# A change to a kernel

A Trainium2 kernel in raw Bass. Each change is traced through the code before it is run; then its result is given, and at the end why.

## The inputs

The reference program's inputs, by name, type and shape:

~~~text
x: float32 [16, 112, 256]
cond_1024: float32 [16, 256]
ctx_1024: float32 [16, 375, 256]
L0_xcond_attn1_wq: float32 [256, 1024]
L0_xcond_attn1_wk: float32 [256, 1024]
L0_xcond_attn1_wv: float32 [256, 1024]
L0_xcond_attn1_wo: float32 [1024, 256]
L0_xcond_attn1_bo: float32 [256]
L0_xcond_attn2_wq: float32 [256, 1024]
L0_xcond_attn2_wk: float32 [256, 1024]
L0_xcond_attn2_wv: float32 [256, 1024]
L0_xcond_attn2_wo: float32 [1024, 256]
L0_xcond_attn2_bo: float32 [256]
L0_xcond_ff_w1: float32 [256, 2048]
L0_xcond_ff_b1: float32 [2048]
L0_xcond_ff_w2: float32 [1024, 256]
L0_xcond_ff_b2: float32 [256]
L0_xcond_norm1_w: float32 [256, 512]
L0_xcond_norm1_b: float32 [512]
L0_xcond_norm2_w: float32 [256, 512]
L0_xcond_norm2_b: float32 [512]
L0_xcond_norm3_w: float32 [256, 512]
L0_xcond_norm3_b: float32 [512]
L0_ffn_router_w: float32 [256, 64]
L0_ffn_shared_gate_w: float32 [256, 128]
L0_ffn_shared_up_w: float32 [256, 128]
L0_ffn_shared_down_w: float32 [128, 256]
L0_ffn_expert_gate_k: float32 [64, 256, 128]
L0_ffn_expert_up_k: float32 [64, 256, 128]
L0_ffn_expert_down_k: float32 [64, 128, 256]
L1_xcond_ln1_w: float32 [256]
L1_xcond_ln1_b: float32 [256]
L1_xcond_ln2_w: float32 [256]
L1_xcond_ln2_b: float32 [256]
L1_xcond_Wq: float32 [1024, 256]
L1_xcond_Wkv: float32 [2048, 256]
L1_xcond_Wo: float32 [256, 1024]
L1_ffn_W1: float32 [8, 256, 1024]
L1_ffn_b1: float32 [8, 1024]
L1_ffn_W2: float32 [8, 1024, 256]
L1_ffn_b2: float32 [8, 256]
L1_ffn_Wr: float32 [256, 8]
L1_ffn_br: float32 [8]
~~~

## The kernel

This version passes the check below. Parts that the changes do not touch are left out, as marked.

~~~python
from contextlib import ExitStack
import concourse.bass as bass
from concourse import mybir
F32 = mybir.dt.float32
I32 = mybir.dt.int32
ALU = mybir.AluOpType
ACT = mybir.ActivationFunctionType
AXX = mybir.AxisListType.X
PE, DVE = mybir.EngineType.PE, mybir.EngineType.DVE
B, T, D = 16, 112, 256
S = 375
H, DH = 16, 64
INNER = H * DH
P = 128
DC = D // P
IC = INNER // P
SC = 125
NS = S // SC
KV = S + T
KC = 122
NK = 4
# ... lines 22 to 24 left out
QSCALE = 1.0 / 8.0
TOK = B * T
RSQRT_SEED = float(0x5F3759DF)
class Tally:
# ... lines 29 to 33 left out
    def next(self, n=1):
        self.k += n
        return self.base + self.k
    def now(self):
        return self.base + self.k
# ... lines 39 to 60 left out
    def __init__(self, turn, i, unroll=4):
        self.turn = unroll // 4 * turn + i // 4
# ... lines 63 to 65 left out
def build(nc, a, out, stop=None):
    with ExitStack() as ctx:
# ... lines 68 to 85 left out
        hT1, hT2 = hT[:, 0], hT[:, 1]
        qT1, kT1 = sb("qT1", [P, IC, T]), sb("kT1", [P, IC, T])
        v1 = sb("v1", [P, 1, INNER])
        qT2 = qT1
        kT2 = sb("kT2", [P, IC, KV])
        v2 = sb("v2", [SC, NK, INNER])
# ... lines 92 to 99 left out
        spreadA = mlp[0:T, 1024:2048].rearrange("t (h d) -> t h d", h=H)
# ... lines 101 to 117 left out
        before = sb("before", [P, P])
# ... lines 119 to 132 left out
        hall = v2[0:T].rearrange("t c n -> t (c n)").rearrange("t (b d) -> t b d", b=B)
        flat = kT2[:].rearrange("p c n -> p (c n)")
# ... lines 135 to 184 left out
        UNROLL = 8
# ... lines 186 to 189 left out
        psO = ps("psO", [P, 2, 512])
        def wview(off, c, n):
            return W[:, off:off + c * n].rearrange("p (c n) -> p c n", c=c)
        wq1, wk1, wv1, wq2, wk2, wv2 = (wview(2048 * i, 2, 1024) for i in range(6))
# ... lines 194 to 202 left out
        w_in = {n: sem("w_in_" + n) for n in ("nw", "q1", "k1", "v1", "o1", "k2", "v2", "q2", "o2", "f1", "f2")}
# ... lines 204 to 207 left out
        act_full, act_evac = sem("act_full"), sem("act_evac")
        dve_full, dve_evac = sem("dve_full"), sem("dve_evac")
        scores_ready, max_ready, probs_ready = sem("scores_ready"), sem("max_ready"), sem("probs_ready")
# ... lines 211 to 304 left out
                self.xg_in = [sem(f"xg_in{n}_{i}") for i in range(4)]
                self.ring_in = [sem(f"ring_in{n}_{i}") for i in range(ring)]
                self.y_stored = [sem(f"y_stored{n}_{i}") for i in range(4)]
                if n == 0:
                    self.yk_in = [sem("yk_in")]
        HEADS1 = [[h0 + 2 * i for i in range(4)] for h0 in (0, 1, 8, 9)]
        PAIRS = H // 2
# ... lines 312 to 318 stand in the diff
            return psT[:, i, :] if slot == 2 else psG[:, order[slot][i], :]
        def scores_slot(u):
            return (u // 2 + u % 2) % 3
        def turned_slot(u):
            return (u // 2 + 2 + u % 2) % 3
        def chunks(keys, size):
            return [(k, min(size, keys - k)) for k in range(0, keys, size)]
# ... lines 326 to 337 left out
        def _(sp):
# ... lines 339 to 346 left out
            load(wq1, "q1", "wq1")
            load(wk1, "k1", "wk1")
            load(wv1, "v1", "wv1")
            sp.dma_start(ctxT[:, :, 0:S], a["ctxT"][0].rearrange("(c p) s -> p c s", p=P)).then_inc(ctx_in, 16)
# ... lines 351 to 353 left out
            load(wv2, "v2", "wv2")
# ... lines 355 to 376 left out
            def next_context(b):
                sp.wait_ge(dve_evac, JOBS_BEFORE + DVE_JOBS * b + V2_JOB)
                sp.dma_start(ctxT[:, :, 0:S],
# ... lines 380 to 387 left out
            sp.wait_ge(dve_evac, BLOCK1_JOBS)
# ... lines 389 to 391 left out
            sp.dma_start(ctxr[:], a["ctx"][0].rearrange("(c p) d -> p c d", p=SC)).then_inc(ctxr_in, 16)
            store_rows(B - 1)
            def experts0(l, s):
                sp.wait_ge(s.tables, 1)
                def weights(turn, i, wait):
                    rank = l.R * turn + i
                    if wait:
                        last = sp.value_load(lrow[0:1, bass.ds(rank - l.R, 1)], min_val=0, max_val=l.NBLK)
                        sp.wait_ge(s.y_full, last + 1)
# ... lines 401 to 423 left out
            def experts1(l, s):
# ... lines 425 to 432 left out
                for e in range(4, l.E):
                    last = sp.value_load(lrow[0:1, e - 4:e - 3], min_val=0, max_val=l.NBLK)
                    sp.wait_ge(s.y_done, last + 1)
# ... lines 436 to 446 left out
            def context_of(b):
                sp.wait_ge(lat_ready, b)
                sp.dma_start(ctxr[:], a["ctx"][bass.ds(b, 1)].rearrange("o (c p) d -> p (o c) d", p=SC)).then_inc(ctxr_in, 16)
# ... lines 450 to 468 left out
        def _(pool):
            nc.gpsimd.memset(ident[:], 0.0).then_inc(consts, 1)
            pool.wait_ge(consts, 1)
            nc.gpsimd.affine_select(out=ident[:], in_=ident[:], compare_op=ALU.not_equal, fill=1.0, base=0,
# ... lines 473 to 477 left out
            nc.gpsimd.affine_select(out=before[:], in_=ones[:], compare_op=ALU.is_ge, fill=0.0, base=-1,
                                    pattern=[[1, P]], channel_multiplier=-1).then_inc(consts, 1)
            nc.gpsimd.affine_select(out=upto[:], in_=upto[:], compare_op=ALU.is_ge, fill=0.0, base=0,
# ... lines 481 to 487 left out
            def chain(ins):
                ins.then_inc(pool_step, 1)
                wait_apart(pool, pool_step, step.next())
            def note(ins):
                ins.then_inc(pool_step, 1)
                step.next()
# ... lines 494 to 518 left out
            def context_rows(b, done=None):
                wait_apart(pool, ctx_stats, b + 1)
                inverse_root(nc.gpsimd, chain, cry[:, 0:NS], cmv[:, 0:NS, 1], crt[:, 0:NS], cve[:, 0:NS])
                for c in range(NS):
                    e = nc.gpsimd.tensor_scalar(ctxn[:, c, :], ctxr[:, c, :], cmv[0:SC, c, 0:1], cry[0:SC, c:c + 1],
# ... lines 524 to 537 left out
            def scatters_behind(b, first, n):
                for k in range(n):
                    wait_apart(pool, dve_evac, JOBS_BEFORE + DVE_JOBS * b + SCATTER_JOBS[first + k])
                    scatter_piece(first + k)
# ... lines 542 to 547 left out
            def batch(b, first, last):
                if not first:
                    normalise_tile(b - 1)
                wait_apart(pool, dve_evac, JOBS_BEFORE + DVE_JOBS * b + R1_JOB)
                nc.gpsimd.tensor_tensor(R1b[:], R1[:], rows[:, 1, :], ALU.add).then_inc(r1b_ready, 1)
                if not last:
                    norm1(b + 1)
                if first:
# ... lines 556 to 568 stand in the diff
                        if i == 0:
                            scatter_tile(b - 1)
                        for k in range(4 * i + (i == 0), 4 * i + 4):
                            scatter_piece(k)
                if not first:
                    wait_apart(pool, S0.scat_a, 16 * L0E.K * b)
            batch(0, True, False)
# ... lines 576 to 710 left out
        def _(pe):
# ... lines 712 to 714 left out
            def bank_for_act():
                n = act.next()
                if not (isinstance(n, int) and n <= 2):
                    pe.wait_ge(act_evac, n - 2)
                return psG[:, act.turn, :]
            def bank_for_dve():
                n = dve.next()
                if not (isinstance(n, int) and n <= 2):
                    pe.wait_ge(dve_evac, n - 2)
                return psG[:, 2 + dve.turn, :]
            def evacuated():
                pe.wait_ge(act_evac, act.now())
                pe.wait_ge(dve_evac, dve.now())
            def held(a, d):
                pe.wait_ge(act_evac, act.now() - a)
                pe.wait_ge(dve_evac, dve.now() - d)
                banks = {(act.turn - k) % 2: (act_evac, act.now() - k) for k in range(a)}
                banks.update({2 + (dve.turn - k) % 2: (dve_evac, dve.now() - k) for k in range(d)})
                return banks
            def only_act():
                n = act.next()
                pe.wait_ge(act_evac, n - 1)
                return psG[:, 0, :]
            def only_dve():
                n = dve.next()
                pe.wait_ge(dve_evac, n - 1)
                return psG[:, 2, :]
            def spread_half(spread, g, bank):
                pe.wait_ge(rinv_ready, sums.next())
# ... lines 744 to 748 left out
            def self_scores(g):
                for j in range(4):
                    for i in range(2):
                        mm = nc.tensor.matmul(psG[0:T, 1 + 2 * i, j * T:(j + 1) * T],
                                              qT1[DH * i:DH * i + DH, 4 * g + j, :], kT1[DH * i:DH * i + DH, 4 * g + j, :],
# ... lines 754 to 756 left out
            def self_turn(u):
                pe.wait_ge(probs_ready, unit.now() + u + 1)
                if u >= 2:
                    pe.wait_ge(copied_dve, cd.now() + u - 1)
# ... lines 761 to 764 left out
            def self_outputs(g):
                pe.wait_ge(copied_dve, cd.now() + 2 * g + 2)
                for j in range(4):
                    for i in range(2):
                        h = 8 * g + 2 * j + i
                        mm = nc.tensor.matmul(psO[DH * i:DH * i + DH, g, j * T:(j + 1) * T], v1[0:T, 0, h * DH:(h + 1) * DH],
                                              probsT[0:T, g, i, j * T:(j + 1) * T], start=True, stop=True)
                mm.then_inc(outputs_ready, 1)
            def attention(order, qT, kT, v, keys, size, spread, banks={}, fill=None, late=None):
                ch = chunks(keys, size)
                u0, a0, d0 = unit.now(), ca.now(), cd.now()
                free_for_scores, free_for_outputs = {}, {}
                def scores(u):
# ... lines 778 to 783 left out
                    for i in range(2):
                        if u < 2 and order[slot][i] in banks:
                            pe.wait_ge(*banks[order[slot][i]])
# ... lines 787 to 789 left out
                def turn(u):
                    if u == 0 and "T" in banks:
                        pe.wait_ge(*banks["T"])
# ... lines 793 to 799 left out
                def outputs(u):
# ... lines 801 to 804 left out
                    for c, (k0, kn) in enumerate(ch):
                        for i in range(2):
                            h = 2 * u + i
                            mm = nc.tensor.matmul(psO[DH * i:DH * i + DH, u // 4, (u % 4) * T:(u % 4 + 1) * T],
# ... lines 809 to 813 left out
                for k in range(0, PAIRS, 2):
                    scores(k)
                    scores(k + 1)
                    if k == 0 and late:
                        free_for_scores, free_for_outputs = late()
                    if k:
                        outputs(k - 2)
                        outputs(k - 1)
                    turn(k)
                    turn(k + 1)
                if fill:
                    fill(0)
                outputs(PAIRS - 2)
                outputs(PAIRS - 1)
                for g in range(2):
                    spread_half(spread, g, psT[:, g, :])
                if fill:
                    fill(1)
                unit.next(H)
                ca.next(PAIRS)
                cd.next(PAIRS)
            def project_T(wt, hT, n0, nchunks, bank):
                for j in range(nchunks):
                    for c in range(DC):
                        mm = nc.tensor.matmul(bank[:, j * T:(j + 1) * T], wt[:, c, n0 + j * P:n0 + (j + 1) * P],
                                              hT[:, c, :], start=(c == 0), stop=(c == DC - 1))
                return mm
            def keys_T(wt, n0, j, src, n, bank):
# ... lines 842 to 851 left out
            def project_out(wo, oT_, n, turned=True):
                bank = bank_for_dve()
                for c in range(n):
                    if turned and c % 4 == 0:
                        pe.wait_ge(oT_ready, outs.next())
                    mm = nc.tensor.matmul(bank[0:T, 0:D], oT_[:, c, :], wo[:, c, :], start=(c == 0), stop=(c == n - 1))
                mm.then_inc(dve_full, 1)
            def transpose_h(hn):
                bank = bank_for_act()
                for c in range(DC):
                    mm = nc.tensor.transpose(bank[:, c * T:(c + 1) * T], hn[:, c * P:(c + 1) * P], ident[0:T, 0:T])
                mm.then_inc(act_full, 1)
            def half_qk(w, name, side):
                if first:
                    pe.wait_ge(w_in[name], 16)
                if side == 0:
                    project_T(w, hT1, 0, 4, bank_for_act()).then_inc(act_full, 1)
                else:
                    project_T(w, hT1, 512, 4, bank_for_dve()).then_inc(dve_full, 1)
            def keys2(j, alone=False):
                if j % 2 == 0:
                    keys_T(wk2, 0, j, ctxT, S, only_act() if alone else bank_for_act()).then_inc(act_full, 1)
                else:
                    keys_T(wk2, 0, j, ctxT, S, only_dve() if alone else bank_for_dve()).then_inc(dve_full, 1)
            def values2(c, alone=False, sides=(0, 1)):
                if 0 in sides:
                    values(wv2, 0, ctxT, c * SC, SC, 0, only_act() if alone else bank_for_act()).then_inc(act_full, 1)
                if 1 in sides:
                    values(wv2, 0, ctxT, c * SC, SC, 1, only_dve() if alone else bank_for_dve()).then_inc(dve_full, 1)
            def val1():
                if first:
                    pe.wait_ge(w_in["v1"], 16)
                values(wv1, 0, hT1, 0, T, 0, bank_for_act()).then_inc(act_full, 1)
                values(wv1, 0, hT1, 0, T, 1, bank_for_dve()).then_inc(dve_full, 1)
# ... lines 886 to 897 left out
            affine_terms(bank_for_dve(), 0, 1).then_inc(dve_full, 1)
            affine_terms(psO[:, 0, :], 1, 3).then_inc(aff_full, 1)
# ... lines 900 to 902 left out
            pe.wait_ge(act_evac, act.now())
            for side in range(2):
                half_qk(wq1, "q1", side)
            for side in range(2):
                half_qk(wk1, "k1", side)
# ... lines 908 to 923 left out
            def tile_ranks(r):
                pe.wait_ge(S0.mask_ok, r + 1)
                nc.tensor.matmul(psT[0:T, 0, 0:64], ones[0:T, 0:T], cumr[:], start=True, stop=False)
                nc.tensor.matmul(psT[0:T, 0, 0:64], before[0:T, 0:T], mskr[:], start=False,
                                 stop=True).then_inc(S0.ranks_full, 1)
            def self_attention():
                before_a, before_d = act.now(), dve.now()
                keys2(4, True)
                pe.wait_ge(act_evac, before_a)
                pe.wait_ge(dve_evac, before_d)
# ... lines 934 to 940 left out
                pe.wait_ge(w_in["v2"], 16)
# ... lines 942 to 944 left out
                spread_half(spreadA, 0, psG[:, 1, :])
                self_turn(3)
                values2(0, True, (1,))
                self_outputs(1)
                spread_half(spreadA, 1, psT[:, 1, :])
                unit.next(4)
                cd.next(4)
# ... lines 952 to 961 stand in the diff
                    tile_T(b - 1)
                pe.wait_ge(w_in["o1"], 16)
                project_out(wo1, oT, IC)
                if not begin:
                    tile_logits(b - 1)
                values2(1)
# ... lines 968 to 970 left out
                hT2_done = act.now()
                values2(2, sides=(1,))
                pe.wait_ge(w_in["q2"], 16)
                pe.wait_ge(act_evac, hT2_done)
                project_T(wq2, hT2, 0, 4, bank_for_act()).then_inc(act_full, 1)
                q2_done = act.now()
# ... lines 977 to 991 stand in the diff
                    val1()
                    pe.wait_ge(ctx_in, 16 * b + 32)
                    keys2(0)
                    keys2(1)
                pe.wait_ge(hn2_ready, 2 * b + 2)
                transpose_h(hn2)
                hT2_done = act.now()
                if not last:
                    keys2(2)
                pe.wait_ge(act_evac, hT2_done)
                pe.wait_ge(w_in["f1"], 16)
                for half in range(2):
                    project_T(fw1, hT2, DFF + 512 * half, 4, bank_for_act()).then_inc(act_full, 1)
                    project_T(fw1, hT2, 512 * half, 4, bank_for_dve()).then_inc(dve_full, 1)
                uT_done = dve.now()
                if not last:
                    keys2(3)
                pe.wait_ge(w_in["f2"], 16)
                pe.wait_ge(dve_evac, uT_done)
# ... lines 1011 to 1037 left out
            def shared_down(g):
# ... lines 1039 to 1041 left out
                for i in range(4):
                    mm = nc.tensor.matmul(psO[0:T, i // 2, D * (i % 2):D * (i % 2) + D], hS[:, g, T * i:T * (i + 1)],
# ... lines 1044 to 1048 left out
            pe.wait_ge(act_evac, act.now())
            shared_up(0, 0)
            shared_up(0, 1)
            pe.wait_ge(dve_evac, dve.now())
# ... lines 1053 to 1056 left out
            tile_ranks(B - 1)
# ... lines 1058 to 1107 left out
            def tables1():
# ... lines 1109 to 1120 left out
                nc.tensor.matmul(psO[0:NB_, 0, 0:1], gmat[0:E, 0:NB_], ecol[0:E, 6:7], start=True,
                                 stop=True).then_inc(S0.rows_full, 1)
                pe.wait_ge(S0.idrow_ok, 3)
                nc.tensor.transpose(psO[:, 1, 0:NB_], idrowf[0:NB_, 0, :], ident[0:NB_, 0:NB_]).then_inc(S0.idT_full, 1)
# ... lines 1125 to 1131 left out
            def blocks0(l, s):
# ... lines 1133 to 1137 left out
                slots = [pe.alloc_register(f"ring_slot{i}") for i in range(UNROLL)]
                def weights(c, i, k):
                    if k:
                        return lower[i % UNROLL][:, 256 * c:256 * c + 256]
                    slot = pe.snap(slots[i % UNROLL], min_val=0, max_val=(l.R - 1) * l.wsize)
                    return W[:, bass.ds(RING + slot + 256 * c, 256)]
                def load_upper(j, i):
                    pe.reg_load((slots[i % UNROLL], slots[(i + 1) % UNROLL]), urow[0:1, bass.ds(j, 2)])
                def pair(turn, i, lo, hi=0):
# ... lines 1147 to 1173 left out
                    if lo >= 2:
                        for k in range(i - 4, i - 2):
# ... lines 1176 to 1180 left out
                            for h in range(2):
                                mm = nc.tensor.matmul(psO[half * h:half * h + half, j.m2, 0:D],
# ... lines 1183 to 1245 left out
            def transpose_kv(b):
                pe.wait_ge(lat_ready, b + 1)
                for c in range(DC):
# ... lines 1249 to 1252 left out
                    nc.tensor.transpose(bank[:, S:KV], latn[:, c * P:(c + 1) * P],
                                        ident[0:T, 0:T]).then_inc(act_full if c == 0 else dve_full, 1)
            def late_kv(b):
                pe.wait_ge(lat_ready, b + 1)
                for c in range(DC):
                    n = act.next() if c == 0 else dve.next()
                    for i in range(NS):
                        nc.tensor.transpose(psO[:, 1 - c, i * SC:(i + 1) * SC], ctxn[:, i, c * P:(c + 1) * P],
                                            ident[0:SC, 0:SC])
                    nc.tensor.transpose(psO[:, 1 - c, S:KV], latn[:, c * P:(c + 1) * P],
                                        ident[0:T, 0:T]).then_inc(act_full if c == 0 else dve_full, 1)
                return {}, {0: (dve_evac, dve.now()), PAIRS // 2: (act_evac, act.now())}
            def keysL():
                for j in range(IC):
                    if j % 2 == 0:
                        keys_T(wkvL, 0, j, ctxT, KV, bank_for_act()).then_inc(act_full, 1)
                    else:
                        keys_T(wkvL, 0, j, ctxT, KV, bank_for_dve()).then_inc(dve_full, 1)
            def valuesL(c):
                k0, kn = chunks(KV, KC)[c]
                values(wkvL, INNER, ctxT, k0, kn, 0, bank_for_act()).then_inc(act_full, 1)
                values(wkvL, INNER, ctxT, k0, kn, 1, bank_for_dve()).then_inc(dve_full, 1)
            def queriesL():
                lat = ctxT[:, :, S:KV]
                project_T(wqL, lat, 0, 4, bank_for_act()).then_inc(act_full, 1)
                project_T(wqL, lat, 512, 4, bank_for_dve()).then_inc(dve_full, 1)
            def rest_L(r=None):
                valuesL(1)
                queriesL()
                if r is not None:
# ... lines 1283 to 1285 left out
                if r is not None:
                    tile_ranks1(r)
            def transpose_context(b):
                pe.wait_ge(S0.ctx0_ready, b + 1)
                for c in range(DC):
                    bank = bank_for_act() if c == 0 else bank_for_dve()
                    for i in range(NS):
                        mm = nc.tensor.transpose(bank[:, i * SC:(i + 1) * SC], ctxn[:, i, c * P:(c + 1) * P],
                                                 ident[0:SC, 0:SC])
                    mm.then_inc(act_full if c == 0 else dve_full, 1)
            def transpose_latents(b):
                pe.wait_ge(lat_ready, b + 1)
                for c in range(DC):
                    bank = bank_for_act() if c == 0 else bank_for_dve()
                    nc.tensor.transpose(bank[:, 0:T], latn[:, c * P:(c + 1) * P],
                                        ident[0:T, 0:T]).then_inc(act_full if c == 0 else dve_full, 1)
# ... lines 1302 to 1304 left out
            for j in range(0, IC, 2):
                keys_T(wkvL, 0, j, ctxT, S, bank_for_act()).then_inc(act_full, 1)
                keys_T(wkvL, 0, j + 1, ctxT, S, bank_for_dve()).then_inc(dve_full, 1)
# ... lines 1308 to 1312 left out
            project_T(wkvL, ctxT[:, :, S:KV], 0, 4, bank_for_act()).then_inc(act_full, 1)
            project_T(wkvL, ctxT[:, :, S:KV], 512, 4, bank_for_dve()).then_inc(dve_full, 1)
            valuesL(NK - 1)
            def batchL(b, more, more2, routed=True):
                if more:
                    banks = held(2, 2)
                else:
                    banks = held(0, 0)
                if routed:
                    banks["T"] = (S0.ranks_read, B + b - 1)
                attention(LATENT, qT2, kT2, v2, KV, KC, spreadL, banks, None,
# ... lines 1324 to 1360 left out
        def _(act):
            jobs, unit, scaled = Tally(), Tally(), Tally()
            def filled(alone=False):
                wait_apart(act, act_full, jobs.next())
                return psG[:, 0 if alone else jobs.turn, :]
            def spread_half(g, bank):
                act.wait_ge(scale_full, scaled.next())
                nc.scalar.activation(scaleS[:, g], bank[:, 0:4 * T], ACT.Copy).then_inc(scale_ready, 1)
            def self_exps(u):
                act.wait_ge(max_ready, unit.now() + u + 1)
# ... lines 1371 to 1374 left out
            def attention(order, keys, size, late=None):
                nb = len(chunks(keys, size))
                u0 = unit.now()
                def exp(u, i):
                    act.wait_ge(max_ready, u0 + 2 * u + i + 1)
                    h = 2 * u + i
                    nc.scalar.activation(probs[:, 2 * (u % 2) + i, 0:keys], pair_bank(order, scores_slot(u), i)[0:T, 0:keys],
                                         ACT.Exp, bias=nmax[:, h:h + 1],
                                         accum_out=rsum[:, h:h + 1]).then_inc(probs_ready, 1)
                def copy(u):
                    act.wait_ge(probsT_ready, u0 + 2 * u + 2)
                    nc.scalar.activation(probsT[0:size, u % 2, 1, 0:nb * T],
                                         pair_bank(order, turned_slot(u), 1)[0:size, 0:nb * T],
                                         ACT.Copy).then_inc(copied_act, 1)
                for k in range(0, PAIRS, 2):
                    for u in (k, k + 1):
                        exp(u, 0)
                        exp(u, 1)
                    copy(k)
                    copy(k + 1)
                    if late and k < 4:
                        late(k // 2 + 2)
                unit.next(H)
                for g in range(2):
                    spread_half(g, psT[:, g, :])
            def copy4(dst, scale=None):
                bank = filled()
                kw = {"scale": scale} if scale else {}
                nc.scalar.activation(dst, bank[:, 0:4 * T].rearrange("p (j t) -> p j t", j=4), ACT.Copy,
                                     **kw).then_inc(act_evac, 1)
            def affine(hT, n, b):
# ... lines 1406 to 1410 left out
                e.then_inc(act_evac, 1)
            def keys2(j, alone=False):
                bank = filled(alone)
                nc.scalar.activation(kT2[:, j, 0:S], bank[:, 0:S], ACT.Copy).then_inc(act_evac, 1)
            def values2(c, alone=False):
                bank = filled(alone)
                nc.scalar.activation(v2[0:SC, c, 0:512], bank[0:SC, :], ACT.Copy).then_inc(act_evac, 1)
            def val1():
                bank = filled()
                nc.scalar.activation(v1[0:T, 0, 0:512], bank[0:T, :], ACT.Copy).then_inc(act_evac, 1)
# ... lines 1421 to 1423 left out
            affine(hT1, 0, 0)
            copy4(qT1[:, 0:4, :], QSCALE)
            copy4(kT1[:, 0:4, :])
# ... lines 1427 to 1432 left out
            def batch(b, begin, last):
# ... lines 1434 to 1440 left out
                unit.next(4)
                spread_half(0, psG[:, 1, :])
                spread_half(1, psT[:, 1, :])
                if not begin:
                    tile_scores(b - 1)
                values2(1)
                values2(2)
                if begin:
                    act.wait_ge(aff_done, 2)
                affine(hT2, 1, b)
                copy4(qT2[:, 0:4, :], QSCALE)
                if not last:
                    affine(hT1, 0, b + 1)
# ... lines 1454 to 1460 stand in the diff
                if not last:
                    keys2(2)
                for half in range(2):
                    bank = filled()
                    for j in range(4):
                        f = 4 * half + j
                        e = nc.scalar.activation(gel[:, f, :], bank[:, j * T:(j + 1) * T], ACT.Gelu,
                                                 bias=cols[:, FB + FC + f:FB + FC + f + 1])
                    e.then_inc(act_evac, 1)
            batch(0, True, False)
            with act.Fori(1, B - 1) as b:
                jobs.enter(b - 1, ACT_JOBS)
# ... lines 1473 to 1475 left out
            for t in (jobs, unit, scaled):
# ... lines 1477 to 1498 left out
            def blocks0(l, s):
# ... lines 1500 to 1504 left out
                slots = [act.alloc_register(f"lower_slot_act{i}") for i in range(2)]
                def read_rank(j, i):
                    act.reg_load(loaded_rank, brow[0:1, bass.ds(2 * j + 1, 1)])
                    act.reg_alu(ranks[i % 2], loaded_rank, 0, ALU.max)
                    act.reg_alu(slots[i % 2], ranks[i % 2], l.R - 1, ALU.bitwise_and)
                    act.reg_alu(slots[i % 2], slots[i % 2], l.wsize, ALU.mult)
                def copy_up(j, i):
                    act.wait_ge(s.loaded, act.snap(ranks[i % 2], min_val=0, max_val=l.E - 1) + 1)
                    at = act.snap(slots[i % 2], min_val=0, max_val=(l.R - 1) * l.wsize)
# ... lines 1514 to 1519 left out
                def pair(turn, i, lo, hi=0):
# ... lines 1521 to 1527 left out
                    if lo >= 2:
                        for k in range(i - 4, i - 2):
# ... lines 1530 to 1532 left out
                            nc.scalar.activation(ysb0[:, j.m, :], psO[:, j.m2, 0:D], ACT.Copy).then_inc(s.y_done, 1)
# ... lines 1534 to 1571 left out
            def copy_kv(b):
                bank = filled()
                nc.scalar.activation(ctxT[:, 0, 0:S], bank[:, 0:S], ACT.Identity, bias=cols[:, LN1B:LN1B + 1],
                                     scale=cols[:, LN1W:LN1W + 1])
                nc.scalar.activation(ctxT[:, 0, S:KV], bank[:, S:KV], ACT.Identity,
                                     bias=affL[:, 2, bass.ds(b, 1)],
                                     scale=affL[:, 0, bass.ds(b, 1)]).then_inc(act_evac, 1)
            def late_kv(b, s):
                if s == 2:
                    wait_apart(act, act_full, jobs.next())
                    nc.scalar.activation(ctxT[:, 0, 0:S], psO[:, 1, 0:S], ACT.Identity, bias=cols[:, LN1B:LN1B + 1],
                                         scale=cols[:, LN1W:LN1W + 1])
                if s == 3:
                    nc.scalar.activation(ctxT[:, 0, S:KV], psO[:, 1, S:KV], ACT.Identity,
                                         bias=affL[:, 2, bass.ds(b, 1)],
                                         scale=affL[:, 0, bass.ds(b, 1)]).then_inc(act_evac, 1)
            def copy_context():
                bank = filled()
                nc.scalar.activation(ctxT[:, 0, 0:S], bank[:, 0:S], ACT.Identity, bias=cols[:, LN1B:LN1B + 1],
                                     scale=cols[:, LN1W:LN1W + 1]).then_inc(act_evac, 1)
            def copy_latents(b):
                bank = filled()
                nc.scalar.activation(ctxT[:, 0, S:KV], bank[:, 0:T], ACT.Identity, bias=affL[:, 2, b:b + 1],
                                     scale=affL[:, 0, b:b + 1]).then_inc(act_evac, 1)
            def keysL(n=KV):
                for j in range(0, IC, 2):
                    bank = filled()
                    nc.scalar.activation(kT2[:, j, 0:n], bank[:, 0:n], ACT.Copy).then_inc(act_evac, 1)
            def valuesL(c):
                kn = chunks(KV, KC)[c][1]
                bank = filled()
                nc.scalar.activation(v2[0:kn, c, 0:512], bank[0:kn, :], ACT.Copy).then_inc(act_evac, 1)
            def values_queriesL():
                valuesL(0)
                valuesL(1)
                copy4(qT2[:, 0:4, :], QSCALE)
# ... lines 1608 to 1610 left out
            keysL(S)
# ... lines 1612 to 1614 left out
            copy4(qT2[:, 0:4, :], QSCALE)
            copy4(kT2[:, 0:4, S:KV])
            valuesL(NK - 1)
            def batchL(b, more, more2, first=False):
                attention(LATENT, KV, KC, (lambda s: late_kv(b + 1, s)) if more and not first else None)
# ... lines 1620 to 1625 left out
            with act.Fori(1, B - 2) as b:
                jobs.enter(b - 1, ACTL_JOBS)
# ... lines 1628 to 1630 left out
            for t in (jobs, unit, scaled):
# ... lines 1632 to 1637 left out
        def _(dve):
            jobs, unit, step, halves, gels = Tally(), Tally(), Tally(), Tally(), Tally()
            def chain(ins):
                ins.then_inc(dve_step, 1)
                wait_apart(dve, dve_step, step.next())
            def note(ins):
                ins.then_inc(dve_step, 1)
                step.next()
            def filled(alone=False):
                dve.wait_ge(dve_full, jobs.next())
                return psG[:, 2 if alone else 2 + jobs.turn, :]
# ... lines 1649 to 1655 left out
            def statistics(first, last):
                for b in range(first, last):
                    e = nc.vector.bn_stats(st[0:T, b, :], X[:, b, :])
                return e
            def means(first, last):
                for b in range(first, last):
                    e = nc.vector.bn_aggr(mv[0:T, b, :], st[0:T, b, :])
                chain(e)
                return nc.vector.tensor_copy(mu1[:, first:last], mv[0:T, first:last, 0])
# ... lines 1665 to 1684 left out
            nc.vector.tensor_copy(st[:, 0, 0:1], aff[:, 0, 0:1]).then_inc(dve_evac, 1)
            dve.wait_ge(aff_full, 1)
            affine_terms(psO[:, 0, :], 1, 3)
# ... lines 1688 to 1705 left out
            def scaled_outputs():
                for g in range(2):
                    done = halves.next()
                    dve.wait_ge(scale_ready, done)
                    dve.wait_ge(outputs_ready, done)
                    nc.vector.tensor_tensor(oT[:, 4 * g:4 * g + 4, :].rearrange("p c t -> p (c t)"), psO[:, g, 0:4 * T],
                                            scaleS[:, g], ALU.mult).then_inc(oT_ready, 1)
            def self_sum(u):
                hs = HEADS1[u]
                dve.wait_ge(probs_ready, unit.now() + u + 1)
                return nc.vector.tensor_reduce(rsum[:, hs[0]:hs[-1] + 1:2],
                                               probs[:, u, 0:4 * T].rearrange("t (h k) -> t h k", h=4), AXX, ALU.add)
            def self_invert(g):
                chain(nc.vector.reciprocal(rinv[:, 8 * g:8 * g + 8], rsum[:, 8 * g:8 * g + 8]))
                spread_half(spreadA, g)
            def self_max(u):
                hs = HEADS1[u]
                dve.wait_ge(scores_ready, unit.now() + u + 1)
# ... lines 1724 to 1726 left out
            def self_copy(u):
                dve.wait_ge(probsT_ready, unit.now() + u + 1)
                nc.vector.tensor_copy(probsT[0:T, u // 2, u % 2, :], psT[0:T, u % 2, 0:4 * T]).then_inc(copied_dve, 1)
            def attention(order, keys, size, spread, between=None, late=None):
                nb = len(chunks(keys, size))
                u0 = unit.now()
                for k in range(0, PAIRS, 2):
                    for u in (k, k + 1):
                        for i in range(2):
                            dve.wait_ge(scores_ready, u0 + 2 * u + i + 1)
                            nc.vector.tensor_reduce(nmax[:, 2 * u + i:2 * u + i + 1],
                                                    pair_bank(order, scores_slot(u), i)[0:T, 0:keys], AXX, ALU.max,
                                                    negate=True).then_inc(max_ready, 1)
                    if k == 0 and late:
                        late()
                    if k == 4:
                        invert_half(spread, 0, u0 + H // 2)
                    if between:
                        between(k // 2, 0)
                    for u in (k, k + 1):
                        dve.wait_ge(probsT_ready, u0 + 2 * u + 1)
                        nc.vector.tensor_copy(probsT[0:size, u % 2, 0, 0:nb * T],
                                              pair_bank(order, turned_slot(u), 0)[0:size, 0:nb * T]).then_inc(copied_dve, 1)
                    if between:
                        between(k // 2, 1)
                unit.next(H)
                invert_half(spread, 1, unit.now())
                scaled_outputs()
            def late_queries():
# ... lines 1756 to 1761 stand in the diff
                if scale:
                    nc.vector.tensor_scalar(dst, src, scale, None, ALU.mult).then_inc(dve_evac, 1)
                else:
                    nc.vector.tensor_copy(dst, src).then_inc(dve_evac, 1)
            def keys2(j, alone=False):
                bank = filled(alone)
                nc.vector.tensor_copy(kT2[:, j, 0:S], bank[:, 0:S]).then_inc(dve_evac, 1)
            def values2(c, alone=False):
                bank = filled(alone)
                nc.vector.tensor_copy(v2[0:SC, c, 512:1024], bank[0:SC, :]).then_inc(dve_evac, 1)
            def val1():
                bank = filled()
                nc.vector.tensor_copy(v1[0:T, 0, 512:1024], bank[0:T, :]).then_inc(dve_evac, 1)
            copy4(qT1[:, 4:8, :], QSCALE)
            copy4(kT1[:, 4:8, :])
# ... lines 1777 to 1782 left out
            def settled():
                wait_apart(dve, dve_step, step.now())
            def measure_tile(r, i):
                if i == 0:
                    wait_apart(dve, dve_evac, jobs.now())
# ... lines 1788 to 1810 left out
            def places(r):
                wait_apart(dve, S0.ranks_full, r + 1)
                nc.vector.tensor_tensor(slotr[:], psT[0:T, 0, 0:64], basef[:], ALU.add).then_inc(S0.ranks_read, 1)
            def slots(r, i):
                if i == 0:
                    wait_apart(dve, S0.ranks_read, r + 1)
                    note(nc.vector.tensor_tensor(cumr[:], cumr[:], mskr[:], ALU.add))
                if i < 8:
                    settled()
                    note(nc.vector.scalar_tensor_tensor(repr_[:], iotaf[0:T, 0:64], tofr[:, i:i + 1], slotr[:],
                                                        ALU.is_equal, ALU.mult, accum_out=slofr[:, i:i + 1]))
                if i == 8:
                    settled()
                    nc.vector.tensor_copy(sloti[:, bass.ds(r, 1), :].rearrange("t o k -> t (o k)"),
                                          slofr[:]).then_inc(S0.slots_ok, 1)
                    note(nc.vector.tensor_reduce(wsum[:], topr[:], AXX, ALU.add))
                if i == 9:
                    settled()
                    note(nc.vector.tensor_scalar(wsum[:], wsum[:], 1e-9, None, ALU.add))
                if i == 10:
                    settled()
                    note(nc.vector.reciprocal(wsum[:], wsum[:]))
                if i == 12:
# ... lines 1834 to 1846 stand in the diff
                for c in range(NS):
                    e = nc.vector.bn_stats(cst[0:SC, c, :], ctxr[:, c, :])
                chain(e)
                for c in range(NS):
                    e = nc.vector.bn_aggr(cmv[0:SC, c, :], cst[0:SC, c, :])
                e.then_inc(ctx_stats, 1)
            def batch(b, begin, last):
# ... lines 1854 to 1856 left out
                if begin:
                    chain(statistics(12, B))
                    means(2, B).then_inc(stats_done, 1)
                if not begin:
                    measure_tile(b - 1, 0)
                keys2(7, True)
                if not begin:
# ... lines 1864 to 1877 left out
                unit.next(4)
                scaled_outputs()
                if not begin:
# ... lines 1881 to 1883 left out
                nc.vector.tensor_tensor(R1[:], bank[0:T, 0:D], xnb, ALU.add).then_inc(dve_evac, 1)
                wait_apart(dve, dve_evac, jobs.now())
                layernorm(hn2[:], R1[:], T).then_inc(hn2_ready, 1)
                values2(1)
                if not begin:
                    choose(b - 1, 0)
                values2(2)
                if not begin:
# ... lines 1892 to 1901 stand in the diff
                wait_apart(dve, dve_evac, jobs.now())
                layernorm(hn2[:], R2[:], T).then_inc(hn2_ready, 1)
                if not last:
                    val1()
                    keys2(1)
                for half in range(2):
                    bank = filled()
                    dve.wait_ge(act_evac, gels.next())
# ... lines 1910 to 1913 left out
                    e.then_inc(dve_evac, 1)
                if not last:
# ... lines 1916 to 1918 left out
                nc.vector.tensor_tensor(X[:, bass.ds(b, 1), :].rearrange("t o d -> t (o d)"), bank[0:T, 0:D], R2b[:],
                                        ALU.add).then_inc(dve_evac, 1)
            gels.base, gels.k = JOBS_BEFORE + ACT_JOBS - 2, 0
            batch(0, True, False)
            with dve.Fori(1, B - 1) as b:
                jobs.enter(b - 1, DVE_JOBS)
# ... lines 1925 to 1930 left out
            for t in (jobs, unit, step, halves):
# ... lines 1932 to 1948 left out
            def shared_add(g):
                for i in range(2):
                    b = 4 * g + 2 * i
                    dve.wait_ge(S0.sh_y, 2 * g + i + 1)
                    nc.vector.tensor_tensor(X[:, b:b + 2, :].rearrange("t b d -> t (b d)"), psO[0:T, i, :],
                                            X[:, b:b + 2, :].rearrange("t b d -> t (b d)"),
                                            ALU.add).then_inc(S0.sh_done, 1)
            def blocks_of_experts(s, E):
                dve.wait_ge(S0.counts_full, 1 if s is S0 else 2)
                piece = (L0E if s is S0 else L1E).piece
# ... lines 1959 to 1961 left out
                if s is S0:
# ... lines 1963 to 1965 left out
                return nc.vector.tensor_scalar(ecol[0:E, 2:3], ecol[0:E, 1:2], 0.0, None, ALU.is_gt if s is S0 else ALU.is_ge)
# ... lines 1967 to 1981 left out
            def tables0():
# ... lines 1983 to 1989 left out
                places(B - 1)
                for i in range(4):
                    slots(B - 1, i)
                settled()
                nc.vector.tensor_copy(sloti[:, B - 1, 0:4], slofr[:, 0:4]).then_inc(S0.slots_half, 1)
                for i in range(4, 8):
                    slots(B - 1, i)
# ... lines 1997 to 1999 left out
                for i in range(9, 13):
                    slots(B - 1, i)
# ... lines 2002 to 2028 left out
            def shared():
# ... lines 2030 to 2040 left out
                for c in range(NS):
                    e = nc.vector.tensor_scalar(ctxn[:, c, :], ctxr[:, c, :], cmv[0:SC, c, 0:1], cry[0:SC, c:c + 1],
# ... lines 2043 to 2080 left out
            def tables1():
# ... lines 2082 to 2106 left out
                nc.vector.tensor_scalar(ids[:, 0:NB_], psO[:, 1, 0:NB_], -1.0, 0.0, ALU.add, ALU.max).then_inc(s.ids_in, 1)
# ... lines 2108 to 2110 left out
            def blocks0(l, s):
# ... lines 2112 to 2114 left out
                slots = [dve.alloc_register(f"lower_slot_dve{i}") for i in range(2)]
# ... lines 2116 to 2194 left out
            def add_rows(b, k):
                if k == 0:
                    wait_apart(dve, S0.yk_in[0], 16 * L0E.K * (b + 1))
                else:
                    wait_apart(dve, dve_step, step.now())
# ... lines 2200 to 2239 left out
            def copy_kv(b):
# ... lines 2241 to 2243 left out
                nc.vector.tensor_scalar(ctxT[:, 1, S:KV], bank[:, S:KV], affL[:, 1, bass.ds(b, 1)],
                                        affL[:, 3, bass.ds(b, 1)], ALU.mult, ALU.add).then_inc(dve_evac, 1)
            def late_kv(b):
                dve.wait_ge(dve_full, jobs.next())
                nc.vector.tensor_scalar(ctxT[:, 1, 0:S], psO[:, 0, 0:S], cols[:, LN1W + 1:LN1W + 2],
                                        cols[:, LN1B + 1:LN1B + 2], ALU.mult, ALU.add)
                nc.vector.tensor_scalar(ctxT[:, 1, S:KV], psO[:, 0, S:KV], affL[:, 1, bass.ds(b, 1)],
                                        affL[:, 3, bass.ds(b, 1)], ALU.mult, ALU.add).then_inc(dve_evac, 1)
            def copy_context():
                bank = filled()
                nc.vector.tensor_scalar(ctxT[:, 1, 0:S], bank[:, 0:S], cols[:, LN1W + 1:LN1W + 2],
                                        cols[:, LN1B + 1:LN1B + 2], ALU.mult, ALU.add).then_inc(dve_evac, 1)
            def copy_latents(b):
                bank = filled()
                nc.vector.tensor_scalar(ctxT[:, 1, S:KV], bank[:, 0:T], affL[:, 1, b:b + 1], affL[:, 3, b:b + 1],
                                        ALU.mult, ALU.add).then_inc(dve_evac, 1)
# ... lines 2260 to 2268 left out
            def keysL(behind=None, n=KV):
                for j in range(1, IC, 2):
                    bank = filled()
                    nc.vector.tensor_copy(kT2[:, j, 0:n], bank[:, 0:n]).then_inc(dve_evac, 1)
                    if behind:
                        behind(j // 2)
            def valuesL(c):
                kn = chunks(KV, KC)[c][1]
                bank = filled()
                nc.vector.tensor_copy(v2[0:kn, c, 512:1024], bank[0:kn, :]).then_inc(dve_evac, 1)
# ... lines 2279 to 2308 left out
            def batchL(b, more, more2, more3, turned=True):
# ... lines 2310 to 2317 left out
                if more:
                    behind = (lambda i: ahead(b + 2, more3, i)) if more2 else None
# ... lines 2320 to 2325 left out
                nc.vector.tensor_tensor(xb, bank[0:T, 0:D], xb, ALU.add).then_inc(dve_evac, 1)
                wait_apart(dve, dve_evac, jobs.now())
# ... lines 2328 to 2352 left out
            dve.wait_ge(dve_evac, jobs.now())
# ... lines 2354 to 2399 left out
~~~

## The check

Each version is built for the chip and then run in the instruction-level simulator with its race detector on. The run must end, and the outputs must be finite and agree with the reference within bounds. A version can fail by a data race, a semaphore race, a deadlock, NaN or inf, wrong values, a read of memory that it has not written, or a refusal by the build. The simulator fills memory that was never written with NaN and refuses most reads of bytes that still belong to an earlier tile.

## Change 1, to the kernel above

~~~diff
--- before.py
+++ after.py
@@ -312,7 +312,7 @@
         FIRST, LATENT = ((1, 2), (0, 3)), ((0, 3), (1, 2))
         JOBS_BEFORE = 6
         ACT_JOBS, DVE_JOBS, R1_JOB, V2_JOB, R2_JOB = 16, 16, 4, 6, 10
-        SCATTER_JOBS = (0, 8, 9, 11, 12, 13, 14, 15)
+        SCATTER_JOBS = (0, 9, 10, 11, 12, 13, 14, 15)
         BLOCK1_JOBS = JOBS_BEFORE + DVE_JOBS * (B - 1) + R2_JOB - 2
         ACTL_JOBS, DVEL_JOBS = 10, 11
         def pair_bank(order, slot, i):
@@ -556,13 +556,13 @@
                     roots_of_rest()
                 if not first and not last:
                     scatter_tile(b - 1)
-                    scatters_behind(b, 1, 2)
+                    scatters_behind(b, 1, 1)
                 wait_apart(pool, dve_evac, JOBS_BEFORE + DVE_JOBS * b + R2_JOB - 2 * last)
                 chain(nc.gpsimd.tensor_tensor(R2b[:], R2[:], rows[:, 2, :], ALU.add))
                 nc.gpsimd.tensor_tensor(R2b[:], R2b[:], X[:, bass.ds(b, 1), :].rearrange("t o d -> t (o d)"),
                                         ALU.add).then_inc(r2b_ready, 1)
                 if not first and not last:
-                    scatters_behind(b, 3, 5)
+                    scatters_behind(b, 2, 6)
                 if last:
                     for i in range(2):
                         wait_apart(pool, dve_evac, JOBS_BEFORE + DVE_JOBS * b + R2_JOB - 1 + i)
@@ -952,10 +952,12 @@
             def late_queries():
                 dve.next()
                 project_T(wq2, hT2, 512, 4, psO[:, 1, :]).then_inc(dve_full, 1)
-                return {PAIRS // 2: (dve_evac, dve.now())}, {}
-            def ranked_queries(r):
-                tile_ranks(r)
-                return late_queries()
+                return {PAIRS // 2: (dve_evac, dve.now())}
+            def next_keys():
+                pe.wait_ge(act_evac, act.now())
+                dve.next()
+                project_T(wk1, hT1, 0, 4, psO[:, 0, :]).then_inc(dve_full, 1)
+                return {0: (dve_evac, dve.now())}
             def batch(b, begin, last):
                 self_attention()
                 if not begin:
@@ -977,15 +979,27 @@
                 if not last:
                     pe.wait_ge(hn1_ready, b + 2)
                     transpose_h(hn1)
-                pe.wait_ge(act_evac, q2_done)
-                banks = held(1, 1) if not last else held(0, 1)
+                if last:
+                    pe.wait_ge(act_evac, q2_done)
+                    banks = held(0, 1)
+                    second = None
+                else:
+                    a, d = act.now(), dve.now()
+                    banks = {act.turn: (act_evac, a), 2 + dve.turn: (dve_evac, d)}
+                    second = late_queries()
+                    pe.wait_ge(act_evac, a - 1)
+                    pe.wait_ge(dve_evac, d - 1)
                 if not begin:
                     banks["T"] = (S0.ranks_read, b)
-                attention(FIRST, qT2, kT2, v2, S, SC, spreadA, banks, None if last else lambda side: half_qk(wq1, "q1", side),
-                          late_queries if begin else lambda: ranked_queries(b - 1))
+                def late():
+                    if not begin:
+                        tile_ranks(b - 1)
+                    if last:
+                        return late_queries(), {}
+                    return second, next_keys()
+                attention(FIRST, qT2, kT2, v2, S, SC, spreadA, banks, None if last else lambda side: half_qk(wq1, "q1", side), late)
                 if not last:
-                    for side in range(2):
-                        half_qk(wk1, "k1", side)
+                    project_T(wk1, hT1, 512, 4, bank_for_act()).then_inc(act_full, 1)
                 pe.wait_ge(w_in["o2"], 16)
                 project_out(wo2, oT, IC)
                 if not last:
@@ -1454,7 +1468,7 @@
                 attention(FIRST, S, SC)
                 if not last:
                     copy4(qT1[:, 0:4, :], QSCALE)
-                    copy4(kT1[:, 0:4, :])
+                    copy4(kT1[:, 4:8, :])
                     val1()
                     keys2(0)
                 affine(hT2, 2, b)
@@ -1756,6 +1770,10 @@
                 dve.wait_ge(dve_full, jobs.next())
                 nc.vector.tensor_scalar(qT2[:, 4:8, :], psO[:, 1, 0:4 * T].rearrange("p (j t) -> p j t", j=4), QSCALE, None,
                                         ALU.mult).then_inc(dve_evac, 1)
+            def next_keys():
+                dve.wait_ge(dve_full, jobs.next())
+                nc.vector.tensor_copy(kT1[:, 0:4, :], psO[:, 0, 0:4 * T].rearrange("p (j t) -> p j t",
+                                                                                 j=4)).then_inc(dve_evac, 1)
             def copy4(dst, scale=None):
                 bank = filled()
                 src = bank[:, 0:4 * T].rearrange("p (j t) -> p j t", j=4)
@@ -1834,13 +1852,14 @@
                     settled()
                     nc.vector.tensor_scalar(wgt[:, bass.ds(r, 1), :].rearrange("t o k -> t (o k)"), topr[:], wsum[:],
                                             None, ALU.mult)
-            def routed_queries(r):
-                places(r)
-                slots(r, 0)
-                slots(r, 1)
+            def queries_and_keys(r, last):
+                if r is not None:
+                    places(r)
                 late_queries()
+                if not last:
+                    next_keys()
             def route_piece(r, k, behind):
-                for i in (((), (2,)), ((3, 4), (5, 6)), ((7,), (8, 9)), ((10, 12), ()))[k][behind]:
+                for i in (((), (0, 1, 2)), ((3, 4), (5, 6)), ((7,), (8, 9)), ((10, 12), ()))[k][behind]:
                     slots(r, i)
             def measure_context(b):
                 dve.wait_ge(ctxr_in, 16 * b + 16)
@@ -1892,10 +1911,9 @@
                     choose(b - 1, 1)
                     choose(b - 1, 2)
                 attention(FIRST, S, SC, spreadA, None if begin else lambda k, behind: route_piece(b - 1, k, behind),
-                          late_queries if begin else lambda: routed_queries(b - 1))
+                          lambda: queries_and_keys(None if begin else b - 1, last))
                 if not last:
                     copy4(qT1[:, 4:8, :], QSCALE)
-                    copy4(kT1[:, 4:8, :])
                 bank = filled()
                 dve.wait_ge(r1b_ready, b + 1)
                 nc.vector.tensor_tensor(R2[:], bank[0:T, 0:D], R1b[:], ALU.add).then_inc(dve_evac, 1)
~~~

### Trace

**Step 1. Hunks in order.**
- Constants: `SCATTER_JOBS` entries 1 and 2 change from 8, 9 to 9, 10.
- Pool: pieces split 1 + 6 around the R2b adds, instead of 2 + 5.
- PE helpers: `late_queries` returns one dict. New `next_keys` puts `wk1` columns 0..511 into `psO[:, 0, :]`, signalled on `dve_full`. `ranked_queries` is gone.
- PE batch: when not last, `late_queries` (`psO[:, 1, :]`) moves ahead of attention. `late()` does `tile_ranks` then `next_keys`. Afterwards only the upper keys are projected, on an ACT bank.
- ACT: `copy4` now fills `kT1[:, 4:8, :]`.
- DVE: new `next_keys` writes `kT1[:, 0:4, :]` from `psO[:, 0]`. Slots 0 and 1 move from `late` into `route_piece(…, 0, 1)`, and the trailing k1 copy is dropped.

**Step 2. DVE job counts.** PE order per batch: keys2(5)=1, keys2(7)=2, values2(0)=3, project_out=4 (R1_JOB), values2(1)=5, values2(2)=6 (V2_JOB), late queries=7. Formerly q1 side 1=8, k1 side 1=9, project_out=10. Now next_keys=8, q1 side 1=9, project_out=10 (R2_JOB). After it come val1 11, keys2(1) 12, up projections 13 and 14, keys2(3) 15, down 16. The total stays 16. DVE consumes late_queries 7, next_keys 8, copy4(qT1 4:8) 9, R2 10, so the two orders match. In the last batch there is no next_keys and no q1, giving queries 7 and R2 8, which equals `R2_JOB - 2 * last`.

**Step 3. ACT job counts.** q2 is 7, transpose hn1 is 8, q1 side 0 is 9, and the wk1 half at 512 is 10. ACT does `copy4(qT1[:, 0:4])` as 9 and `copy4(kT1[:, 4:8])` as 10. Columns 512..1023 are chunks 4..7, and `next_keys` columns 0..511 are chunks 0..3. Halves and destinations agree.

**Step 4. Start of attention, `banks`.** With a=8, d=6 in batch 0 terms (plus bases), the new dict is `{act.turn: (act_evac, 8), 2 + dve.turn: (dve_evac, 6)}`, taken before `dve.next()`. The former `held(1, 1)` gave the same dict and waited for 7 and 5. The new waits `a - 1` and `d - 1` are 7 and 5. The removed wait on `q2_done` (7) is met by `a - 1`. Local `a` shadows the input dict only inside PE's `batch`; no printed line there uses `a[...]`.

**Step 5. Is `psO[:, 1]` free for the earlier query projection?** Its last attention data are `self_outputs(1)`, read by `scaled_outputs`, which increments `oT_ready`. `project_out(wo1, oT, IC)` waits for both halves before this point. hT2 is complete: `pe.wait_ge(act_evac, hT2_done)` stands before the first q2 projection. Formerly, in middle batches, `tile_ranks` waited for `mask_ok` first. Could router logits of the tile be in `psO[:, 1]` and be read by `choose`? The bodies of `tile_T`, `tile_logits` and `choose` are left out. ACT's `tile_scores` stands before its `values2(1)`, so an ACT read of them precedes the `hT2_done` evacuation. A DVE read could not be excluded from printed lines, and none is shown.

**Step 6. Is `psO[:, 0]` free for the next keys?** The same `oT_ready` pair covers it, and in middle batches the `mask_ok` wait in `tile_ranks` comes first too. In batch 0 the `aff_full` terms there were already overwritten by self_outputs(0). Four chunks of 112 are 448 fp32 columns, inside one bank. Each chunk's start and stop matmuls are consecutive, so clearing the bank's bits does not break an open group. hT1 for b+1 is ready: `pe.wait_ge(act_evac, act.now())` waits for 8, the affine of the transposed hn1.

**Step 7. Attention's outputs versus these banks.** `late()` returns `{4: (dve_evac, 7)}` and `{0: (dve_evac, 8)}`. Lines 778–804 are partly left out, but `late_kv` shows the convention: the second dict gates outputs by u. outputs(0) writes `psO[:, 0]` after evac 8; outputs(4) follows scores(4), gated on 7, which also covers `qT2[:, 4:8]`. The last batch returns `late_queries(), {}`, a proper pair.

**Step 8. Deadlock in `late`?** PE: scores 0 and 1, tile_ranks, wait for act_evac 8, next_keys, then turn(0). ACT reaches affine(hT1) before its attention and needs only act_full 8, already issued. DVE: four maxima from scores 0 and 1, `places` on ranks_full, queries on dve_full 7, keys on 8. PE's turn(0) waits for ranks_read b through `banks["T"]`, and `places(b - 1)` raises it to b. Outputs(0) comes after turn(1). No cycle.

**Step 9. Changed bank of q1 side 1.** It was job 8 and is now job 9, so it takes the other of banks 2 and 3. FIRST slot 0 is banks (1, 2), slot 1 is (0, 3). For unit 7: `scores_slot` = (3+1)%3 = 1, banks 0 and 3; `turned_slot` = (3+2+1)%3 = 0, banks 1 and 2. If the bank is 3, exp(7, 1) has read it before turn(7) can transpose its probabilities. If it is 2, ACT's copy(7) reads it, and fill(1) follows outputs(7), which consumes that copied probsT. Its wait is among lines left out, but is needed by the unchanged read. `bank_for_dve` asks only for evac 7. project_out, job 10, asks for 8, and its bank has no later psG user outside attention. Job 11 asks for 9, the true previous user.

**Step 10. kT1 overwritten earlier.** DVE writes chunks 0..3 during attention of batch b. The old keys' readers are self_scores, whose `scores_ready` DVE waited for in `self_max`. The next read is self_scores of b+1, behind `pe.wait_ge(dve_evac, before_d)` and `pe.wait_ge(act_evac, before_a)`. Both writers, on DVE and ACT, are covered. PSUM reads and SBUF writes are legal for DVE, one PSUM input.

**Step 11. Routing slots.** The list now runs 0,1,2 | 3,4 | 5,6 | 7 | 8,9 | 10,12: the same set and order as before. slots(r, 0) updates cumr after `ranks_read`, itself after `ranks_full`, so tile_ranks has finished reading cumr. Slot steps keep `settled()`, and the count of `dve_step` increments is unchanged.

**Step 12. Pool.** For a middle batch piece 1 waits for 9 (q1 copy, still after attention, as 8 was), then R2b waits for 10, then pieces 2..7 wait for 10..15. Piece 0 belongs to scatter_tile. Seven remaining pieces both ways. DVE's job 10 needs `r1b_ready`, incremented before scatter_tile; job 9 needs, through PE's wait on `hn1_ready`, Pool's `norm1(b + 1)`, also before scatter_tile. No cycle.

**Step 13. Weighing.** No printed line gives a fault. Riskiest is the early write of `psO[:, 1]`, closed for attention data by `pe.wait_ge(oT_ready, outs.next())` in project_out; what remains is the unseen home of the router's PSUM data. Next is outputs(0) over the new keys, closed by `{0: (dve_evac, dve.now())}`. The forecast is that the version passes, with a data race as the residual risk.

Verdict before the run: it passes the check (chance of passing: 82 in 100).

### Result

The version passed the check. It also gave the right result on a Trainium2 chip.

## Why change 1 passed

A near version failed with a data race:

~~~text
RaceCondition: Single-core race (core 0)
READ(qT1) without proper synchronization with prior op WRITE(qT1) which is DVE instruction #120, but this READ is only synchronized with DVE instructions through #118.
Prior Instruction I-10366 : DVE TensorScalarPtr wait:S[dve_full]>=14 out=[dt.float32@qT1_set:[[896, 128], [1, 448]]] in=[dt.float32@psO_set:[[1024, 128], [1, 448]], 0.125] op0=AluOpType.mult reverse0=False op1=AluOpType.bypass reverse1=False apply_transpose=False is_tensor_scalar_addr=False is_scalar_tensor_tensor=False is_tensor_tensor_scan=False negate_second_output=False  update:S[dve_evac]++1
[cut]
~~~

From that version to this one (the hunks that bear on the fault; 2 others are left out):

~~~diff
--- before.py
+++ after.py
@@ -952,11 +954,9 @@
                 project_T(wq2, hT2, 512, 4, psO[:, 1, :]).then_inc(dve_full, 1)
                 return {PAIRS // 2: (dve_evac, dve.now())}
-            def next_queries():
+            def next_keys():
                 pe.wait_ge(act_evac, act.now())
                 dve.next()
-                project_T(wq1, hT1, 0, 4, psO[:, 0, :]).then_inc(dve_full, 1)
+                project_T(wk1, hT1, 0, 4, psO[:, 0, :]).then_inc(dve_full, 1)
                 return {0: (dve_evac, dve.now())}
-            def next_queries_rest():
-                project_T(wq1, hT1, 512, 4, bank_for_act()).then_inc(act_full, 1)
             def batch(b, begin, last):
                 self_attention()
@@ -997,9 +997,8 @@
                     if last:
                         return late_queries(), {}
-                    return second, next_queries()
-                attention(FIRST, qT2, kT2, v2, S, SC, spreadA, banks, None if last else next_queries_rest, late)
+                    return second, next_keys()
+                attention(FIRST, qT2, kT2, v2, S, SC, spreadA, banks, None if last else lambda side: half_qk(wq1, "q1", side), late)
                 if not last:
-                    for side in range(2):
-                        half_qk(wk1, "k1", side)
+                    project_T(wk1, hT1, 512, 4, bank_for_act()).then_inc(act_full, 1)
                 pe.wait_ge(w_in["o2"], 16)
                 project_out(wo2, oT, IC)
@@ -1469,6 +1468,6 @@
                 attention(FIRST, S, SC)
                 if not last:
-                    copy4(qT1[:, 4:8, :], QSCALE)
-                    copy4(kT1[:, 0:4, :])
+                    copy4(qT1[:, 0:4, :], QSCALE)
+                    copy4(kT1[:, 4:8, :])
                     val1()
                     keys2(0)
@@ -1772,8 +1771,8 @@
                 nc.vector.tensor_scalar(qT2[:, 4:8, :], psO[:, 1, 0:4 * T].rearrange("p (j t) -> p j t", j=4), QSCALE, None,
                                         ALU.mult).then_inc(dve_evac, 1)
-            def next_queries():
+            def next_keys():
                 dve.wait_ge(dve_full, jobs.next())
-                nc.vector.tensor_scalar(qT1[:, 0:4, :], psO[:, 0, 0:4 * T].rearrange("p (j t) -> p j t", j=4), QSCALE, None,
-                                        ALU.mult).then_inc(dve_evac, 1)
+                nc.vector.tensor_copy(kT1[:, 0:4, :], psO[:, 0, 0:4 * T].rearrange("p (j t) -> p j t",
+                                                                                 j=4)).then_inc(dve_evac, 1)
             def copy4(dst, scale=None):
                 bank = filled()
@@ -1913,7 +1912,7 @@
                     choose(b - 1, 2)
                 attention(FIRST, S, SC, spreadA, None if begin else lambda k, behind: route_piece(b - 1, k, behind),
-                          lambda: both_queries(None if begin else b - 1, last))
+                          lambda: queries_and_keys(None if begin else b - 1, last))
                 if not last:
-                    copy4(kT1[:, 4:8, :])
+                    copy4(qT1[:, 4:8, :], QSCALE)
                 bank = filled()
                 dve.wait_ge(r1b_ready, b + 1)
~~~

The tightest spot is the projection that PE now issues inside `late()`, after `scores(0)` and `scores(1)` but before later units. `qT2 = qT1` makes both names one buffer, and attention reads it as `qT2` until unit 7's scores. The line that keeps this right is `project_T(wk1, hT1, 0, 4, psO[:, 0, :])`. Its DVE copy goes to `kT1[:, 0:4, :]`, allocated apart from `kT2`; the old keys' readers, `self_scores`, have finished.

The near version projected `wq1` there and wrote `qT1[:, 0:4, :]`. Its message fits. `dve_full>=14` is `JOBS_BEFORE` 6 plus job 8 of batch 0. The source is 448 elements from the start of `psO`, scaled by 0.125. The output is four chunks of `qT1`. The message does not name the reader; likely it is the PE scores of unit 2, issued before `outputs(0)` waits for that evacuation. Overwritten chunks 2 and 3 would carry the next batch's queries.

Now both q1 halves come through `half_qk(wq1, "q1", side)` in `fill`, behind all scores in PE order. The Trainium skill's TensorE page says matmuls complete in program order, so the `act_full` or `dve_full` increment reaches the copying engine only after every score matmul. The deciding rule, the alias, comes from the code.

The trace in hindsight. The forecast was right. The deciding facts are in step 10, which closes the early write of `kT1` against `self_scores`, and step 7, which places the query evacuation before unit 4. Recounts hold: DVE jobs 7, 8, 9, 10 and 16 in total, ACT jobs 9 and 10, unit 7 slots 1 and 0, scatter pieces 1 + 6.

The trace never mentions `qT2 = qT1`, so it does not say why keys may be projected early and queries may not. Step 13 picks `psO[:, 1]` as riskiest instead. The pass settles, for the simulator, the open doubt of step 5 about the router's PSUM data. Steps 5, 7 and 9 rested partly on left-out lines.

To carry over. When a projection for the next batch is moved into a running attention, look for aliases such as `qT2 = qT1` of its destination, and check that every remaining read of that buffer precedes the evacuation's signal.
